# A change to a kernel

A Trainium2 kernel in raw Bass. Each change is traced through the code before it is run; then its result is given, and at the end why.

## The inputs

From the reference program:

~~~python
kernel_name = 'mk_adaln_attn_ffn_d1_seqx_r8_8a01f5'
~~~

The reference program's inputs, by name, type and shape:

~~~text
x: float32 [64, 32, 512]
itok_B_0_15: int32 [64]
itok_B_0_7: int32 [64]
L0_cond_weights: float32 [16, 32, 32]
L0_attn_Wq: float32 [512, 512]
L0_attn_Wk: float32 [128, 512]
L0_attn_Wv: float32 [128, 512]
L0_attn_Wo: float32 [512, 512]
L0_cond2_W: float32 [512, 512]
L0_cond2_Wr: float32 [8, 512]
L0_cond2_A: float32 [8, 16, 512]
L0_cond2_B: float32 [8, 512, 16]
L0_ffn_W: float32 [512, 512]
L0_ffn_bias: float32 [512]
L0_ffn_A: float32 [16, 16, 512]
L0_ffn_Bf: float32 [16, 512, 16]
L0_ffn_coeffs: float32 [16]
L0_ffn_scales: float32 [16]
~~~

## The kernel

This version passes the check below. Parts that the changes do not touch are left out, as marked.

~~~python
from contextlib import ExitStack
import concourse.bass as bass
from concourse import mybir
import numpy as np
P = 128
NSEQ, S, D = 64, 32, 512
SEQ_PER_TILE = P // S
TILES = NSEQ // SEQ_PER_TILE
PAIRS = TILES // 2
HKV, REP, HD = 8, 4, 16
C = D // P
QKV = D + 2 * HKV * HD
E2, R2 = 8, 16
EF = 16
ROUT = E2 * R2 + E2
FW = ROUT + D
HALF = 320
FW_ROW = 704
OUT_A = HALF - ROUT
NUMBERS = HALF + P
SCALES = 4
HALF_UPDATE = 2 * D + SCALES
LANG_BIAS = 5.0
SCALING = 2.0
MASKED = -1.0e30
CHOOSE_STEPS, GATE_STEPS = 3, 8
# ... lines 27 to 33 left out
K_COS, K_SIN, K_MASK, K_IOTA, K_GROUP, K_ID = np.cumsum([0, S, S, S, E2, HKV]).tolist()
# ... lines 35 to 38 left out
UNIT = 2 * HKV * S
def program(nc, x, xT, cond, lang, wcond, wqkv, wo, w2b2, a2r, wf, afbf, bias, consts, out):
# ... lines 41 to 44 left out
    with ctx:
# ... lines 46 to 54 left out
        cos = const[:, K_COS:K_COS + S]
        sin = const[:, K_SIN:K_SIN + S]
        mask = const[:, K_MASK:K_MASK + S]
        iota = const[:, K_IOTA:K_IOTA + E2]
        group = const[:, K_GROUP:K_GROUP + HKV]
# ... lines 60 to 64 left out
        w2b2_hi, w2b2_lo = pair_of("w2b2", [P, C, D + E2 * R2])
        wfull = sb("wfull", [P, C, D])
        wfull_hi, wfull_lo = pair_of("wfull", [P, C, D])
        QT_hi, QT_lo = pair_of("QT", [P, 2 * SEQ_PER_TILE, REP, S])
        ghT_hi, ghT_lo = pair_of("ghT", [P, P])
        rowmax = sb("rowmax", [P, 2, 2 * HKV])
        rowsum = sb("rowsum", [P, 2, 2 * HKV])
        rowinv = sb("rowinv", [P, 2, 2 * HKV])
        ids = sb("ids", [P, TILES], I32)
        hT_hi, hT_lo = pair_of("hT", [P, C, 2, P])
        Kbd_hi, Kbd_lo = pair_of("Kbd", [P, 2, HKV, P])
        oT_hi, oT_lo = pair_of("oT", [P, REP, 2, SEQ_PER_TILE, S])
        fw_hi, fw_lo = pair_of("fw", [P, C, FW_ROW])
        bc_hi, bc_lo = pair_of("bc", [P, D])
        a2r_sb = sb("a2r_sb", [P, C, ROUT])
# ... lines 80 to 84 left out
        w2b2_raw = sb("w2b2_raw", [P, C, D + E2 * R2])
        wo_raw = w2b2_raw[:, :, 0:D]
        bias_sb = w2b2_raw[:, 2, 0:D]
# ... lines 88 to 100 left out
        att = wqkv_raw[:, 2:4, 0:UNIT].rearrange("p a (g k) -> p a g k", k=S)
# ... lines 102 to 107 left out
        idsf = sb("idsf", [P, TILES])
        lbias = wqkv_raw[:, 0, UNIT:UNIT + TILES * E2].rearrange("p (t e) -> p t e", t=TILES)
        logits = sb("logits", [P, E2])
        top8 = sb("top8", [P, E2])
        idx8 = sb("idx8", [P, E2], U32)
        idxf = sb("idxf", [P, 2])
        gs = sb("gs", [P, 8])
        first = sb("first", [P, E2])
        second = sb("second", [P, E2])
        gates = sb("gates", [P, E2])
# ... lines 118 to 121 left out
        b_out0 = pb("b_out0", [P, 512])
        b_out1 = pb("b_out1", [P, 512])
        b_s = pb("b_s", [P, 512])
# ... lines 125 to 127 left out
        numbers = b_out0[:, NUMBERS:NUMBERS + E2]
        second_beside = b_out0[:, NUMBERS + E2:NUMBERS + 2 * E2]
# ... lines 130 to 134 left out
        def product_banks(p):
            return [b_s, b_mix] if p == PAIRS - 1 else b_q
        def probs_bank(u):
            return b_pt if u % 2 == 0 else b_s
        def output_banks(p, t):
            return b_q if t == 0 and p >= PAIRS - 2 else b_out
        def update_bank(m):
            return [b_out0, b_out1, b_s, b_pt][m]
# ... lines 143 to 147 left out
            return x1_odd if p % 2 else x1_even
        def ghT_parts(p, t):
            return (ghT_hi_last, ghT_lo_last) if (p, t) == (PAIRS - 1, 1) else (ghT_hi, ghT_lo)
        def gated_columns(p, t):
            return output_banks(p, t)[0][:, HALF:HALF + P]
        names = """const_in cond_in wf_in w2_in wo_in a2r_in bias_in zeroed wkv_h wkv_l wq_h wq_l wq_l_pool wo_h wo_l
# ... lines 154 to 160 stand in the diff
        w_first = [sem("w_first_pool"), sem("w_first_sync")]
        wq_in = [sem(f"wq_in{half}") for half in range(2)]
        update_in = [sem(f"update_in{e}") for e in range(2)]
        x_in = [sem(f"x_in{t}") for t in range(2)]
        w_in = [sem(f"w_in{t}") for t in range(2)]
        v_scr = [sem(f"v_scr{t}") for t in range(2)]
        v_in = [sem(f"v_in{t}") for t in range(2)]
        stored = [sem(f"stored{t}") for t in range(2)]
        def pair(k):
            return 0 <= k < PAIRS
        def unit(k, u):
            return UNITS * k + u
        def w2b2_part(early, half):
            return slice(2 * half, 2 * half + 2), slice(0, EARLY) if early else slice(EARLY, D + E2 * R2)
        def first_condition(engine, b):
            at = SEQ_PER_TILE + b
            which = engine.value_load(cond_sb[0:1, at:at + 1], min_val=0, max_val=15)
            engine.dma_start(wbd[S * b:S * b + S, 1, S * b:S * b + S],
# ... lines 179 to 181 left out
        def _(sp):
# ... lines 183 to 187 left out
            def load_condition(n, t, b):
                at = 8 * n + 4 * t + b
                which = sp.value_load(cond_sb[0:1, at:at + 1], min_val=0, max_val=15)
                sp.dma_start(wbd[S * b:S * b + S, t, S * b:S * b + S],
# ... lines 192 to 197 left out
            def spread_v(n, t):
# ... lines 199 to 204 left out
                for g in range(4):
                    dst = Vbd[S * g:S * g + S, t, :, :, HD * g:HD * g + HD]
                    sp.dma_start(dst.rearrange("p b h d -> p (b h) d"), src[:, :, g, :]).then_inc(v_in[t], 16)
# ... lines 208 to 213 left out
            def store(p, t):
                sp.wait_ge(sm["y_sb"], 2 * (2 * p + t) + 2)
                sp.dma_start(out_t[2 * p + t], y[:, t, :]).then_inc(stored[t], 16)
            def load_bias():
                sp.wait_ge(sm["wo_l"], 2)
                sp.wait_ge(sm["wo_l_dve"], 2)
                sp.dma_start(bias_sb, bias.rearrange("(a n) -> a n", a=1).broadcast_to([P, D])
                             ).then_inc(sm["bias_in"], 16)
            def load_residual(p):
                if p > 0:
                    sp.wait_ge(sm["x1_sum"], 2 * p)
# ... lines 225 to 261 left out
            for k in range(PAIRS - 1):
                body(k)
            store(PAIRS - 3, 1)
            load_residual(PAIRS - 1)
            store(PAIRS - 2, 0)
            store(PAIRS - 2, 1)
            store(PAIRS - 1, 0)
            store(PAIRS - 1, 1)
            for t in range(2):
                sp.wait_ge(stored[t], 16 * PAIRS)
                sp.wait_ge(v_scr[t], 16 * PAIRS)
        @block.gpsimd
        def _(pool):
# ... lines 275 to 280 left out
            def subtract(dst, full, high, signal):
                nc.gpsimd.tensor_tensor(dst, full, high.bitcast(F32), ALU.subtract).then_inc(signal, 1)
            def shift(k, u):
                pool.wait_ge(sm["maxed"], unit(k, u) + 1)
                m = rowmax[:, u % 2, :].unsqueeze(2).broadcast_to([P, 2 * HKV, S])
                nc.gpsimd.tensor_tensor(att[:, u % 2], att[:, u % 2], m, ALU.subtract).then_inc(sm["shifted"], 1)
            def normalise(k, u):
                pool.wait_ge(sm["inverted"], unit(k, u) + 1)
                r = rowinv[:, u % 2, :].unsqueeze(2).broadcast_to([P, 2 * HKV, S])
                nc.gpsimd.tensor_tensor(att[:, u % 2], att[:, u % 2], r, ALU.mult).then_inc(sm["normed"], 1)
            def rope_sum(n, j):
# ... lines 292 to 294 left out
                elif n > 0 or j > 1:
                    pool.wait_ge(sm["qT_l"], 2 * n + j - 1)
                width = 2 * P if j == 0 else 4 * P
                dst = k_sum if j == 0 else q_sum
                by_cos, by_sin = rope_scratch(n, j)
                nc.gpsimd.tensor_tensor(dst[:, :], by_cos[:, 0:width], by_sin[:, 0:width],
                                        ALU.add).then_inc(sm["roped"], 1)
# ... lines 302 to 304 left out
            def q_low(n, j):
                pool.wait_ge(sm["qT_h"], 2 * n + j)
                rows = slice(2 * (j - 1), 2 * j)
                subtract(QT_lo[:, :, rows, :], q_sum[:, :].rearrange("p (r b s) -> p b r s", r=2, s=S),
                         QT_hi[:, :, rows, :], sm["qT_l"])
            def k_blocks_low(n, t, h):
                pool.wait_ge(sm["kT_l"], n + 1)
                if n > 0 and t == 1:
                    pool.wait_ge(sm["scored"], unit(n - 1, UNITS - 1) + 1)
                heads = slice(h * HKV // 2, (h + 1) * HKV // 2)
                shape = [P, HKV // 2, P]
                nc.gpsimd.tensor_tensor(Kbd_lo[:, t, heads, :], kT_lo[:, t, :].unsqueeze(1).broadcast_to(shape),
                                        group[:, heads].unsqueeze(2).broadcast_to(shape),
                                        ALU.mult).then_inc(sm["kbd_l"], 1)
            def x1_low(p, h):
                hi, lo = x1_parts(p)
                pool.wait_ge(sm["x1_h"], 2 * p + h + 1)
                subtract(lo[:, 2 * h:2 * h + 2, :], x1[:, 2 * h:2 * h + 2, :], hi[:, 2 * h:2 * h + 2, :], sm["x1_l"])
            def wo_low(c):
                pool.wait_ge(sm["wo_h"], c + 1)
                subtract(wo_lo[:, c, :], wo_raw[:, c, :], wo_hi[:, c, :], sm["wo_l"])
# ... lines 326 to 328 left out
            def router_low():
                pool.wait_ge(sm["a2r_h"], 1)
                subtract(fw_lo[:, :, 0:ROUT], a2r_sb[:, :, :], fw_hi[:, :, 0:ROUT], sm["a2r_l"])
# ... lines 332 to 335 left out
            def body(k):
                n = k + 1
                if k == 0:
                    k_blocks_low(n, 0, 0)
                    shift(k, 2)
                    rope_sum(n, 1)
# ... lines 342 to 350 stand in the diff
                    x1_low(k - 1, 1)
                    normalise(k, 2)
                    rope_sum(n, 0)
                    shift(k, 3)
                    k_low(n)
                    k_blocks_low(n, 0, 0)
# ... lines 357 to 360 left out
                    k_blocks_low(n, 0, 1)
# ... lines 362 to 370 left out
                k_blocks_low(n, 1, 0)
                k_blocks_low(n, 1, 1)
                if k == 0:
                    x1_low(k, 0)
            wq_low(2)
            wq_low(3)
# ... lines 377 to 387 stand in the diff
            k_blocks_low(0, 1, 1)
            normalise(0, 0)
            shift(0, 1)
            wo_low(0)
            normalise(0, 1)
            rope_sum(1, 0)
            k_low(1)
            wo_low(1)
            for k in range(PAIRS - 1):
                body(k)
            q = PAIRS - 1
# ... lines 399 to 405 left out
        def _(act):
# ... lines 407 to 411 left out
            for b in range(SEQ_PER_TILE // 2, SEQ_PER_TILE):
                which = act.value_load(cond_sb[0:1, b:b + 1], min_val=0, max_val=15)
                act.dma_start(wbd[S * b:S * b + S, 0, S * b:S * b + S],
                              wcond[bass.ds(which, 1)].rearrange("a c d -> (a c) d")).then_inc(w_in[0], 16)
            act.dma_start(wqkv_raw[:, :, D:QKV], wqkv[:, :, D:QKV]).then_inc(wkv_in, 16)
            for half in range(2):
                rows = slice(2 * half, 2 * half + 2)
# ... lines 419 to 421 left out
            def wkv_high(half):
                act.wait_ge(wkv_in, 16)
                rows = slice(2 * half, 2 * half + 2)
# ... lines 425 to 447 left out
            def q_high(n, j):
                act.wait_ge(sm["roped"], 3 * n + j + 1)
                if n > 0 and j == 1:
                    act.wait_ge(sm["scored"], unit(n - 1, UNITS - 1) + 1)
                nc.scalar.copy(QT_hi[:, :, 2 * (j - 1):2 * j, :],
                               q_sum[:, :].rearrange("p (r b s) -> p b r s", r=2, s=S)).then_inc(sm["qT_h"], 1)
            def k_blocks_high(n, h):
# ... lines 455 to 458 left out
                for g in range(h * HKV // 2, (h + 1) * HKV // 2):
                    last = nc.scalar.activation(Kbd_hi[:, :, g, :], kT_hi[:, :, :].bitcast(F32), ACT.Identity,
                                                scale=group[:, g:g + 1])
                last.then_inc(sm["kbd_h"], 1)
# ... lines 463 to 477 left out
            def x1_high(p, h):
                act.wait_ge(sm["x1_sum"], 2 * p + h + 1)
                nc.scalar.copy(x1_parts(p)[0][:, 2 * h:2 * h + 2, :], x1[:, 2 * h:2 * h + 2, :]).then_inc(sm["x1_h"], 1)
            def gate_exp(p, t):
                act.wait_ge(sm["gate_steps"], GATE_STEPS * (2 * p + t) + 2)
                nc.scalar.activation(gs[:, 1:2], top8[:, 0:1], ACT.Exp, bias=top8[:, 1:2], scale=-1.0
                                     ).then_inc(sm["gate_exp"], 1)
                act.wait_ge(sm["gate_steps"], GATE_STEPS * (2 * p + t) + CHOOSE_STEPS)
                nc.scalar.copy(idxf[:, :], idx8[:, 0:2]).then_inc(sm["gate_exp"], 1)
            def gh_high(p, t):
                act.wait_ge(sm["ghT"], 2 * p + t + 1)
                nc.scalar.copy(ghT_parts(p, t)[0][:, :], gated_columns(p, t)).then_inc(sm["ghT_h"], 1)
# ... lines 490 to 496 left out
            def router_high():
                act.wait_ge(sm["a2r_in"], 16)
                nc.scalar.copy(fw_hi[:, :, 0:ROUT], a2r_sb[:, :, :]).then_inc(sm["a2r_h"], 1)
            def fused_high(m):
# ... lines 501 to 504 left out
                dst = fw_hi[:, m, ROUT:FW] if m < C else bc_hi[:, :]
                nc.scalar.copy(dst, fused_bank(m)[:, :]).then_inc(sm["fused_h"], 1)
            def body(k):
# ... lines 508 to 518 left out
                if k == 0:
                    o_high(k, 0)
                    exps(k, 2)
                    q_high(n, 1)
# ... lines 523 to 526 left out
                else:
# ... lines 528 to 533 left out
                    q_high(n, 1)
                if pair(p):
                    gate_exp(p, 0)
                value_copy(n)
                probs_T_copy(k, 2)
                if k == 0:
                    probs_T_copy(k, 3)
                    q_high(n, 2)
                    o_high(k, 1)
# ... lines 543 to 551 stand in the diff
                    o_high(k, 1)
                if k == 0:
                    fused_high(C)
                exps(n, 0)
                exps(n, 1)
                x1_high(k, 0)
                if pair(p) and k < PAIRS - 2:
                    gate_exp(p, 1)
# ... lines 560 to 577 left out
            q_high(0, 1)
# ... lines 579 to 583 left out
            q_high(0, 2)
# ... lines 585 to 594 left out
            for k in range(PAIRS - 1):
                body(k)
            q, p = PAIRS - 1, PAIRS - 2
# ... lines 598 to 600 left out
            gate_exp(p - 1, 1)
# ... lines 602 to 605 left out
            gate_exp(p, 0)
# ... lines 607 to 610 left out
            gate_exp(p, 1)
# ... lines 612 to 614 left out
            gate_exp(q, 0)
            gate_exp(q, 1)
# ... lines 617 to 619 left out
        def _(dve):
            def low(dst, full, high, signal):
                nc.vector.tensor_tensor(dst, full, high.bitcast(F32), ALU.subtract).then_inc(signal, 1)
# ... lines 623 to 625 left out
            def rope(n, j):
# ... lines 627 to 637 left out
                elif n > 1 and j == 2:
                    dve.wait_ge(sm["roped"], 3 * n + 1)
                elif n > 0 or j > 0:
# ... lines 641 to 644 left out
                def spread(a):
                    return a[:, 0:S * runs].rearrange("p (b s) -> p b s", s=S)
                src = spread(rope_bank(j))
                by_cos, by_sin = rope_scratch(n, j)
                low_rows, high_rows = slice(0, P // 2), slice(P // 2, P)
                nc.vector.tensor_tensor(spread(by_cos), src, cos.unsqueeze(1).broadcast_to([P, runs, S]),
                                        ALU.mult).then_inc(sm["rope_terms"], 1)
                for to, of in ((low_rows, high_rows), (high_rows, low_rows)):
                    nc.vector.tensor_tensor(spread(by_sin)[to], src[of],
                                            sin[to].unsqueeze(1).broadcast_to([P // 2, runs, S]),
                                            ALU.mult).then_inc(sm["rope_terms"], 1)
            def add_mask(k, u):
                dve.wait_ge(sm["scored"], unit(k, u) + 1)
                nc.vector.tensor_tensor(att[:, u % 2], b_s[:, :].rearrange("p (g k) -> p g k", k=S),
                                        mask.unsqueeze(1).broadcast_to([P, 2 * HKV, S]),
                                        ALU.add).then_inc(sm["masked"], 1)
            def row_max(k, u):
                dve.wait_ge(sm["masked"], unit(k, u) + 1)
                nc.vector.tensor_reduce(rowmax[:, u % 2, :], att[:, u % 2], AX.X, ALU.max).then_inc(sm["maxed"], 1)
            def row_sums(k, u):
                dve.wait_ge(sm["expd"], unit(k, u) + 1)
                nc.vector.tensor_reduce(rowsum[:, u % 2, :], att[:, u % 2], AX.X, ALU.add).then_inc(sm["summed"], 1)
# ... lines 667 to 673 left out
            def add_residual(p, h):
                dve.wait_ge(sm["wo_done"], 2 * p + h + 1)
                dve.wait_ge(sm["xres_in"], 16 * (p + 1))
                nc.vector.tensor_tensor(x1[:, 2 * h:2 * h + 2, :], product_banks(p)[h].rearrange("p (c n) -> p c n", c=2),
                                        xres[:, 2 * h:2 * h + 2, :], ALU.add).then_inc(sm["x1_sum"], 1)
            def x1_low_last(p):
                dve.wait_ge(sm["x1_h"], 2 * p + 2)
                hi, lo = x1_parts(p)
                low(lo[:, 2:4, :], x1[:, 2:4, :], hi[:, 2:4, :], sm["x1_l_last"])
            def gate_counters(start):
                done = [start]
                def count(instruction):
                    done[0] = done[0] + 1
                    instruction.then_inc(sm["gate_steps"], 1)
                def step(instruction):
                    count(instruction)
                    dve.wait_ge(sm["gate_steps"], done[0])
                return count, step
            def language_biases():
                dve.wait_ge(sm["ids_in"], 16)
                dve.wait_ge(sm["const_in"], 16)
                dve.wait_ge(sm["wkv_l"], 2)
                nc.vector.tensor_copy(idsf[:, :], ids[:, :]).then_inc(sm["biased"], 1)
                dve.wait_ge(sm["biased"], 2)
                nc.vector.tensor_tensor(lbias[:, :, :], idsf[:, :].unsqueeze(2).broadcast_to([P, TILES, E2]),
# ... lines 699 to 707 stand in the diff
            def choose_experts(p, t):
# ... lines 709 to 715 stand in the diff
                count, step = gate_counters(GATE_STEPS * (2 * p + t) + CHOOSE_STEPS)
                dve.wait_ge(sm["gate_exp"], 2 * (2 * p + t) + 2)
                own_bank = output_banks(p, t) is b_out
                choices, other = (numbers, second_beside) if own_bank else (iota, second[:, :])
                count(nc.vector.tensor_scalar(first[:, :], choices, idxf[:, 0:1], None, ALU.is_equal))
                count(nc.vector.tensor_scalar(other, choices, idxf[:, 1:2], None, ALU.is_equal))
                step(nc.vector.tensor_scalar(gs[:, 2:3], gs[:, 1:2], 1.0 / SCALING, 1.0 / SCALING, ALU.mult, ALU.add))
                count(nc.vector.reciprocal(gs[:, 3:4], gs[:, 2:3]))
                count(nc.vector.scalar_tensor_tensor(out=gates[:, :], in0=other, scalar=gs[:, 1:2],
                                                     in1=first[:, :], op0=ALU.mult, op1=ALU.add))
            def gate_hidden(p, t):
                low_bank = output_banks(p, t)[0]
                dve.wait_ge(sm["gate_steps"], GATE_STEPS * (2 * p + t + 1))
                if p > 0 or t > 0:
                    dve.wait_ge(sm["ghT"], 2 * p + t)
                nc.vector.scalar_tensor_tensor(out=gh[:, :].rearrange("p (e r) -> p e r", e=E2),
                                               in0=low_bank[:, 0:E2 * R2].rearrange("p (e r) -> p e r", e=E2),
                                               scalar=gs[:, 3:4], in1=gates[:, :].unsqueeze(2).broadcast_to([P, E2, R2]),
                                               op0=ALU.mult, op1=ALU.mult).then_inc(sm["gated"], 1)
            def gh_low(p, t):
                dve.wait_ge(sm["ghT_h"], 2 * p + t + 1)
                hi, lo = ghT_parts(p, t)
                low(lo[:, :], gated_columns(p, t), hi[:, :], sm["ghT_l"])
            def finish(p, t):
                if (p, t) == (0, 0):
                    dve.wait_ge(sm["bias_in"], 16)
                dve.wait_ge(sm["fin2"], 2 * p + t + 1)
                if p > 0:
                    dve.wait_ge(stored[t], 16 * p)
                banks = output_banks(p, t)
# ... lines 746 to 751 stand in the diff
                    dve.wait_ge(sm["wf_in"], 16)
                dve.wait_ge(sm["wprod"], m + 1)
                nc.vector.tensor_tensor(update_bank(m)[:, :], update_bank(m)[:, :], wfull[:, m, :],
                                        ALU.add).then_inc(sm["wfull_sum"], 1)
            def full_low(m):
                dve.wait_ge(sm["wfull_h"], m + 1)
                low(wfull_lo[:, m, :], update_bank(m)[:, :], wfull_hi[:, m, :], sm["wfull_l"])
            def add_identity(m):
                dve.wait_ge(sm["wprod"], C + m + 1)
                block_m = fused_bank(m)[:, P * m:P * m + P]
                nc.vector.tensor_tensor(block_m, block_m, ident, ALU.add).then_inc(sm["fused_sum"], 1)
            def fused_low(m):
                dve.wait_ge(sm["fused_h"], m + 1)
                if m < C:
                    low(fw_lo[:, m, ROUT:FW], fused_bank(m)[:, :], fw_hi[:, m, ROUT:FW], sm["fused_l"])
                else:
                    low(bc_lo[:, :], fused_bank(m)[:, :], bc_hi[:, :], sm["fused_l"])
            def scale_updates():
                dve.wait_ge(update_in[0], 16)
                nc.vector.tensor_tensor(weight[:, :], scales[:, 0, :], scales[:, 1, :], ALU.mult).then_inc(sm["scaled"], 1)
                dve.wait_ge(sm["scaled"], 1)
                for e in range(2):
                    dve.wait_ge(update_in[e], 16)
                    nc.vector.tensor_scalar(bf_sb[e], bf_sb[e], weight[:, e:e + 1], None,
                                            ALU.mult).then_inc(sm["scaled"], 1)
# ... lines 777 to 780 left out
            def wo_low(c):
                dve.wait_ge(sm["wo_h"], c + 1)
                low(wo_lo[:, c, :], wo_raw[:, c, :], wo_hi[:, c, :], sm["wo_l_dve"])
            def wkv_low(half):
                dve.wait_ge(sm["wkv_h"], half + 1)
                rows = slice(2 * half, 2 * half + 2)
                low(wqkv_lo[:, rows, D:QKV], wqkv_raw[:, rows, D:QKV], wqkv_hi[:, rows, D:QKV], sm["wkv_l"])
            def wq_low(c):
                dve.wait_ge(sm["wq_h"], c + 1)
                low(wqkv_lo[:, c, 0:D], wqkv_raw[:, c, 0:D], wqkv_hi[:, c, 0:D], sm["wq_l"])
            def body(k):
                n, p = k + 1, k - 1
                if pair(k - 2):
                    gh_low(k - 2, 1)
# ... lines 795 to 800 stand in the diff
                if pair(k - 2):
                    finish(k - 2, 1)
                o_low(k, 0)
# ... lines 804 to 811 stand in the diff
                    rope(n, 0)
                    add_mask(k, 3)
                    row_max(k, 3)
                    rope(n, 1)
                if k == 0:
                    rope(n, 2)
                row_sums(k, 3)
                row_inverses(k, 3)
# ... lines 820 to 829 stand in the diff
                    gate_hidden(p, 0)
                if pair(p):
                    gh_low(p, 0)
                if k > 0 and pair(n + 1):
                    mix_low(n + 1, 0)
                o_low(k, 1)
# ... lines 836 to 838 left out
                row_max(n, 0)
                add_mask(n, 1)
                if pair(p):
                    finish(p, 0)
                row_max(n, 1)
# ... lines 844 to 846 left out
                row_inverses(n, 0)
                add_residual(k, 0)
                row_sums(n, 1)
                row_inverses(n, 1)
                if pair(p) and k < PAIRS - 2:
                    choose_experts(p, 1)
# ... lines 853 to 858 stand in the diff
            mix_low(0, 0)
            wq_low(0)
            mix_low(0, 1)
            wq_low(1)
            full_weight(0)
            full_weight(1)
# ... lines 865 to 878 left out
            add_identity(1)
            w2b2_low(False, 1)
            add_mask(0, 0)
            row_max(0, 0)
            fused_low(1)
            mix_low(1, 1)
# ... lines 885 to 892 stand in the diff
            rope(1, 0)
            for k in range(PAIRS - 1):
                body(k)
            q, p = PAIRS - 1, PAIRS - 2
            choose_experts(p - 1, 1)
# ... lines 898 to 900 left out
            row_max(q, 2)
            gh_low(p - 1, 1)
            add_mask(q, 3)
            row_max(q, 3)
            row_sums(q, 2)
            row_inverses(q, 2)
            finish(p - 1, 1)
# ... lines 908 to 916 left out
            finish(p, 0)
# ... lines 918 to 922 left out
            finish(p, 1)
            x1_low_last(q)
            choose_experts(q, 0)
            weigh_experts(q, 0)
            gate_hidden(q, 0)
            choose_experts(q, 1)
            weigh_experts(q, 1)
            gate_hidden(q, 1)
# ... lines 931 to 937 stand in the diff
                for c, (sh, sl, mh, ml) in enumerate(chunks):
                    for n, (a, b) in enumerate(((sh, mh), (sh, ml), (sl, mh))):
                        last = nc.tensor.matmul(dst, a, b, start=(first and c == 0 and n == 0),
                                                stop=(final and c == len(chunks) - 1 and n == 2))
                return last
            def mix(n, t):
                pe.wait_ge(x_in[t], 16 * (n + 1))
                if (n, t) == (0, 1):
                    pe.wait_ge(w_first[0], 48)
                    pe.wait_ge(w_first[1], 16)
                else:
                    pe.wait_ge(w_in[t], 64 * (n + 1 - t))
                if n > 0:
                    pe.wait_ge(sm["hT_l"], 2 * n + t)
                for c in range(C):
                    last = nc.tensor.matmul(mix_bank(n, t)[:, P * c:P * c + P], xt[:, t, P * c:P * c + P], wbd[:, t, :],
                                            start=True, stop=True)
                last.then_inc(sm["mixed"], 1)
            def project(n, dst, at):
                for c in range(C):
                    if n == 0 and at == D:
                        pe.wait_ge(sm["wkv_l"], c // 2 + 1)
                    if n == 0 and at == 0:
# ... lines 961 to 964 left out
                    cols = slice(at, at + P)
                    last = split_product(dst, [(wqkv_hi[:, c, cols], wqkv_lo[:, c, cols],
                                                hT_hi[:, c].rearrange("p t n -> p (t n)"),
                                                hT_lo[:, c].rearrange("p t n -> p (t n)"))], c == 0, c == C - 1)
                return last
            def project_kv(n):
                pe.wait_ge(sm["hT_l"], 2 * n + 2)
                if n > 1:
                    pe.wait_ge(sm["x1_sum"], 2 * (n - 2) + 1)
                elif n == 1:
# ... lines 975 to 977 left out
            def project_q_part(n, j, half):
                if half == 0 and j == 2:
                    pe.wait_ge(sm["rope_terms"], 9 * n + 3)
                elif half == 0 and n > 1:
                    pe.wait_ge(sm["x1_sum"], 2 * (n - 2) + 2)
                last = project(n, rope_bank(j)[:, 2 * P * half:2 * P * half + 2 * P], P * (2 * (j - 1) + half))
                if half == 1:
                    last.then_inc(sm["q_done"], 1)
# ... lines 986 to 988 left out
            def transpose_v(n):
# ... lines 990 to 992 left out
                else:
                    pe.wait_ge(sm["oT_l"], 2 * (n - 1) + 1)
                for t in range(2):
                    last = nc.tensor.transpose(b_o[:, P * t:P * t + P], vT[:, P * t:P * t + P], ident)
                last.then_inc(sm["vT"], 1)
# ... lines 998 to 1007 stand in the diff
                    pe.wait_ge(sm["pT_sb"], unit(k, u))
                else:
                    pe.wait_ge(sm["masked"], unit(k, u))
# ... lines 1011 to 1020 stand in the diff
                if unit(k, u) == 0:
                    pe.wait_ge(sm["wfull_l"], C)
                elif u % 2 == 0:
                    pe.wait_ge(sm["pT_sb"], unit(k, u) - 1)
                for b in range(2):
                    for h in range(2):
                        at = HKV * b + 4 * h
                        last = nc.tensor.transpose(probs_bank(u)[:, P * (2 * b + h):P * (2 * b + h) + P],
                                                   att[:, u % 2, at:at + 4].rearrange("p g k -> p (g k)"), ident)
                last.then_inc(sm["pT"], 1)
            def values(k, u):
                t = u // 2
                pe.wait_ge(sm["pT_sb"], unit(k, u) + 1)
                if u % 2 == 0:
                    pe.wait_ge(v_in[t], 64 * (k + 1))
                    pe.wait_ge(sm["v_out"], min(k + t + 1, PAIRS))
                    if k > 0 or t > 0:
                        pe.wait_ge(sm["oT_l"], 2 * k + t)
                for b in range(2):
                    at = 2 * (u % 2) + b
                    for h in range(2):
                        last = nc.tensor.matmul(b_o[64 * h:64 * h + 64, P * at:P * at + P], Vbd[:, t, at, h, :],
                                                PTs[:, u % 2, b, h, :], start=True, stop=True)
                last.then_inc(sm["pv"], 1)
            def output_projection(p, c):
                if p == PAIRS - 1:
                    if c == 0:
                        pe.wait_ge(sm["pT_sb"], unit(p, UNITS - 1) + 1)
                    if c == 2:
                        pe.wait_ge(sm["hT_l"], TILES)
                elif c == 0:
# ... lines 1052 to 1060 left out
                last = split_product(product_banks(p)[c // 2][:, 256 * (c % 2):256 * (c % 2) + 256], o)
                if c % 2:
                    last.then_inc(sm["wo_done"], 1)
            def output_part(p, t, h, part):
                tile = 2 * p + t
                if t == 0 and h == 0:
                    if part == 0:
                        if p < PAIRS - 1:
                            pe.wait_ge(sm["x1_sum"], 2 * p + 2)
                        if p == 0:
                            pe.wait_ge(sm["fused_l"], C + 1)
                            pe.wait_ge(sm["a2r_l"], 1)
                    if p == PAIRS - 1 and part == 1:
                        pe.wait_ge(sm["x1_l_last"], 1)
                    else:
                        pe.wait_ge(sm["x1_l"], 2 * p + part + 1)
                if part == 0:
                    if p == PAIRS - 1 or (p, t) == (PAIRS - 2, 1):
                        pe.wait_ge(sm["y_sb"], 2 * (tile - 2) + h + 1)
                    elif tile > 0 and p < PAIRS - 2:
                        pe.wait_ge(sm["y_sb"], 2 * (tile - 1) + h + 1)
                hi, lo = x1_parts(p)
                tok, cols = slice(P * t, P * t + P), slice(HALF * h, HALF if h == 0 else FW)
                last = split_product(output_banks(p, t)[h][:, 0:cols.stop - cols.start],
                                     [(hi[:, c, tok], lo[:, c, tok], fw_hi[:, c, cols], fw_lo[:, c, cols])
                                      for c in (2 * part, 2 * part + 1)], part == 0, part == 1)
                if h == 0 and part == 1:
                    last.then_inc(sm["fin"], 1)
            def output_layers(p, t, h):
                output_part(p, t, h, 0)
                output_part(p, t, h, 1)
            def transpose_gated(p, t):
                pe.wait_ge(sm["gated"], 2 * p + t + 1)
                nc.tensor.matmul(gated_columns(p, t), gh[:, :], ident, start=False, stop=True, is_transpose=True,
# ... lines 1095 to 1107 stand in the diff
                    pe.wait_ge(update_in[e], 16)
                    pe.wait_ge(sm["scaled"], 2 + e)
                last = nc.tensor.matmul(update_bank(m)[:, :], af_sb[e][:, P * m:P * m + P], bf_sb[e],
                                        start=(e == 0), stop=(e == 1), skip_group_check=True)
                if e == 1:
                    last.then_inc(sm["wprod"], 1)
            def fused_product(m):
# ... lines 1115 to 1118 left out
                cols = slice(P * m, P * m + P)
                for c in range(C):
# ... lines 1121 to 1128 left out
                    last = split_product(fused_bank(m)[:, :], [(w2b2_hi[:, c, cols], w2b2_lo[:, c, cols], wfull_hi[:, c, :],
                                                               wfull_lo[:, c, :])], c == 0, c == C - 1)
                last.then_inc(sm["wprod"], 1)
            def body(k):
# ... lines 1133 to 1136 left out
                if k == 1:
                    mix(n, 1)
# ... lines 1139 to 1141 left out
                if k > 1:
                    mix(n, 1)
# ... lines 1144 to 1146 left out
                if pair(k - 2):
                    add_experts(k - 2, 1)
# ... lines 1149 to 1154 left out
                else:
# ... lines 1156 to 1159 left out
                    output_layers(p, 0, 0)
                    if pair(n + 1):
                        output_layers(p, 0, 1)
                transpose_v(n)
                probs_T(k, 2)
                if k == PAIRS - 2:
                    output_part(p, 0, 1, 0)
# ... lines 1167 to 1173 stand in the diff
                values(k, 2)
# ... lines 1175 to 1182 stand in the diff
                output_projection(k, 1)
                if pair(p) and pair(n + 1):
                    output_layers(p, 1, 0)
                    output_layers(p, 1, 1)
                output_projection(k, 2)
                output_projection(k, 3)
# ... lines 1189 to 1196 left out
            mix(0, 0)
            mix(0, 1)
# ... lines 1199 to 1204 left out
            mix(1, 0)
            fused_product(0)
            fused_product(1)
            mix(1, 1)
# ... lines 1209 to 1212 left out
            for k in range(PAIRS - 1):
                body(k)
            q, p = PAIRS - 1, PAIRS - 2
            output_layers(p - 1, 1, 0)
            probs_T(q, 0)
            output_part(p - 1, 1, 1, 0)
            probs_T(q, 1)
            output_part(p - 1, 1, 1, 1)
# ... lines 1221 to 1229 stand in the diff
            probs_T(q, 2)
            output_part(p, 1, 0, 1)
            probs_T(q, 3)
            output_part(p, 1, 1, 0)
            transpose_gated(p, 0)
            values(q, 2)
            values(q, 3)
            add_experts(p, 0)
            output_part(p, 1, 1, 1)
# ... lines 1239 to 1243 left out
            add_experts(p, 1)
            output_part(q, 0, 0, 0)
            output_part(q, 1, 0, 0)
            output_part(q, 0, 0, 1)
            output_part(q, 1, 0, 1)
            output_layers(q, 0, 1)
            transpose_gated(q, 0)
            output_layers(q, 1, 1)
            transpose_gated(q, 1)
            add_experts(q, 0)
            add_experts(q, 1)
_OUT = (NSEQ, S, D)
def kernel(x, itok_B_0_15, itok_B_0_7, L0_cond_weights, L0_attn_Wq, L0_attn_Wk, L0_attn_Wv, L0_attn_Wo,
           L0_cond2_W, L0_cond2_Wr, L0_cond2_A, L0_cond2_B, L0_ffn_W, L0_ffn_bias, L0_ffn_A, L0_ffn_Bf,
           L0_ffn_coeffs, L0_ffn_scales):
    import concourse.bacc as _bacc
    from concourse.bass_utils import run_bass_kernel_spmd as _run
    def chunked(w, n=C):
        return np.ascontiguousarray(np.asarray(w).reshape(n, P, -1).transpose(1, 0, 2))
    x = np.ascontiguousarray(x)
    q_rows = np.asarray(L0_attn_Wq).reshape(HKV, REP, HD, D).transpose(1, 0, 2, 3).reshape(D, D)
    k_rows = np.asarray(L0_attn_Wk)
    halves = (HKV, 2, HD // 2, D)
    q_rows = q_rows.reshape(REP, *halves).transpose(0, 2, 1, 3, 4).reshape(D, D)
    k_rows = k_rows.reshape(halves).transpose(1, 0, 2, 3).reshape(HKV * HD, D)
    qkv_rows = np.concatenate([q_rows, k_rows, np.asarray(L0_attn_Wv)], 0)
    o_cols = np.asarray(L0_attn_Wo).reshape(D, HKV, REP, HD).transpose(2, 1, 3, 0).reshape(D, D)
    a2 = np.asarray(L0_cond2_A).reshape(E2 * R2, D)
    a2r = np.concatenate([a2, np.asarray(L0_cond2_Wr)], 0).T
    b2 = np.asarray(L0_cond2_B).transpose(1, 0, 2).reshape(D, E2 * R2)
    bf = np.asarray(L0_ffn_Bf).transpose(0, 2, 1).reshape(EF * 16, D)
    lang = np.asarray(itok_B_0_7).reshape(PAIRS, 2, SEQ_PER_TILE, 1)
    lang = np.broadcast_to(lang, (PAIRS, 2, SEQ_PER_TILE, S)).reshape(TILES, P).T
    inv = (1.0 / 10000.0 ** (np.arange(0, HD, 2, dtype=np.float32) / np.float32(HD))).astype(np.float32)
    ang = np.outer(np.arange(S, dtype=np.float32), inv)
    c, s_ = np.cos(ang), np.sin(ang)
    consts = np.zeros((P, K_ALL), np.float32)
    consts[:, K_COS:K_COS + S] = np.tile(c.T, (2 * HKV, 1))
    consts[:, K_SIN:K_SIN + S] = np.concatenate([np.tile(-s_.T, (HKV, 1)), np.tile(s_.T, (HKV, 1))], 0)
    consts[:, K_MASK:K_MASK + S] = np.tile(np.triu(np.full((S, S), MASKED, np.float32), 1), (REP, 1))
    consts[:, K_IOTA:K_IOTA + E2] = np.arange(E2)
    consts[:, K_GROUP:K_GROUP + HKV] = np.tile(np.repeat(np.eye(HKV), HD // 2, 0), (2, 1))
# ... lines 1286 to 1289 left out
    given = {
        "x": x,
        "xT": np.ascontiguousarray(x.reshape(NSEQ * S, D).T),
# ... lines 1293 to 1314 left out
~~~

## The check

Each version is built for the chip and then run in the instruction-level simulator with its race detector on. The run must end, and the outputs must be finite and agree with the reference within bounds. A version can fail by a data race, a semaphore race, a deadlock, NaN or inf, wrong values, a read of memory that it has not written, or a refusal by the build. The simulator fills memory that was never written with NaN and refuses most reads of bytes that still belong to an earlier tile.

## Change 1, to the kernel above

~~~diff
--- before.py
+++ after.py
@@ -154,7 +154,7 @@
             scaled wprod wfull_sum wfull_h wfull_l w2b2_h w2b2_l w2b2_l_dve fused_sum fused_h fused_l a2r_h a2r_l
             mixed hT_h hT_l q_done kv_done rope_terms roped v_copied vT v_out qT_h qT_l kT_h kT_l kbd_h kbd_l
             scored masked maxed shifted expd summed inverted normed pT pT_sb pv oT_h oT_l
-            wo_done x1_sum x1_h x1_l fin gate_steps gate_exp gated ghT ghT_h ghT_l fin2 y_sb
+            wo_done x1_sum x1_h x1_l fin gate_steps gate_exp gated ghT ghT_h ghT_l fin2 fin2_half y_sb
             xres_in ids_in biased x1_l_last w2_rest wo_l_dve"""
         sm = {n: sem(n) for n in names.split()}
         wkv_in = sem("wkv_in")
@@ -342,9 +342,9 @@
                     shift(k, 3)
                     normalise(k, 2)
                     q_low(n, 1)
+                    k_blocks_low(n, 0, 1)
                     normalise(k, 3)
                     rope_sum(n, 2)
-                    k_blocks_low(n, 0, 1)
                     q_low(n, 2)
                 else:
                     shift(k, 2)
@@ -377,11 +377,11 @@
             w2b2_low()
             rope_sum(0, 0)
             k_low(0)
+            k_blocks_low(0, 0, 0)
             rope_sum(0, 1)
-            k_blocks_low(0, 0, 0)
+            k_blocks_low(0, 0, 1)
             q_low(0, 1)
             rope_sum(0, 2)
-            k_blocks_low(0, 0, 1)
             q_low(0, 2)
             k_blocks_low(0, 1, 0)
             shift(0, 0)
@@ -543,9 +543,10 @@
                     mix_high(n + 1, 0)
                 else:
                     probs_T_copy(k, 3)
-                    q_high(n, 2)
                 if pair(p):
                     gh_high(p, 0)
+                if k > 0:
+                    q_high(n, 2)
                 if k > 0:
                     if pair(n + 1):
                         mix_high(n + 1, 0)
@@ -699,9 +700,6 @@
                                         iota.unsqueeze(1).broadcast_to([P, TILES, E2]),
                                         ALU.is_equal).then_inc(sm["biased"], 1)
                 dve.wait_ge(sm["biased"], 3)
-                nc.vector.tensor_scalar(lbias[:, :, :], lbias[:, :, :], LANG_BIAS, None,
-                                        ALU.mult).then_inc(sm["biased"], 1)
-                dve.wait_ge(sm["biased"], 4)
             def place_numbers():
                 dve.wait_ge(sm["fused_l"], C)
                 nc.vector.tensor_copy(numbers, iota).then_inc(sm["biased"], 1)
@@ -709,7 +707,8 @@
                 low_bank = output_banks(p, t)[0]
                 count, step = gate_counters(GATE_STEPS * (2 * p + t))
                 dve.wait_ge(sm["fin"], 2 * p + t + 1)
-                step(nc.vector.tensor_tensor(logits[:, :], low_bank[:, E2 * R2:ROUT], lbias[:, 2 * p + t, :], ALU.add))
+                step(nc.vector.scalar_tensor_tensor(out=logits[:, :], in0=lbias[:, 2 * p + t, :], scalar=LANG_BIAS,
+                                                    in1=low_bank[:, E2 * R2:ROUT], op0=ALU.mult, op1=ALU.add))
                 step(nc.vector.max(top8[:, :], logits[:, :]))
                 count(nc.vector.max_index(idx8[:, :], top8[:, :], logits[:, :]))
             def weigh_experts(p, t):
@@ -746,6 +745,15 @@
                 nc.vector.tensor_tensor(y[:, t, 0:OUT_A], banks[0][:, ROUT:HALF], bias_sb[:, 0:OUT_A],
                                         ALU.add).then_inc(sm["y_sb"], 1)
                 nc.vector.tensor_tensor(y[:, t, OUT_A:D], banks[1][:, 0:FW - HALF], bias_sb[:, OUT_A:D],
+                                        ALU.add).then_inc(sm["y_sb"], 1)
+            def finish_last(p, t):
+                dve.wait_ge(sm["fin2_half"], 1)
+                dve.wait_ge(stored[t], 16 * p)
+                banks = output_banks(p, t)
+                nc.vector.tensor_tensor(y[:, t, OUT_A:D], banks[1][:, 0:FW - HALF], bias_sb[:, OUT_A:D],
+                                        ALU.add).then_inc(sm["y_sb"], 1)
+                dve.wait_ge(sm["fin2"], 2 * p + t + 1)
+                nc.vector.tensor_tensor(y[:, t, 0:OUT_A], banks[0][:, ROUT:HALF], bias_sb[:, 0:OUT_A],
                                         ALU.add).then_inc(sm["y_sb"], 1)
             def full_weight(m):
                 if m == 0:
@@ -795,6 +803,7 @@
                 if k > 0:
                     mix_low(n, 1)
                 if k == 0:
+                    wo_low(2)
                     rope(n, 1)
                 add_mask(k, 2)
                 row_max(k, 2)
@@ -804,8 +813,6 @@
                 if k == 0:
                     add_mask(k, 3)
                     row_max(k, 3)
-                    wo_low(2)
-                    wo_low(3)
                 row_sums(k, 2)
                 row_inverses(k, 2)
                 if k > 0:
@@ -820,10 +827,10 @@
                 if k > 0:
                     rope(n, 2)
                 if k == 0:
+                    wo_low(3)
                     add_identity(3)
                     fused_low(3)
                     place_numbers()
-                    language_biases()
                 if pair(p):
                     choose_experts(p, 0)
                     weigh_experts(p, 0)
@@ -853,6 +860,8 @@
                     weigh_experts(p, 1)
                     gate_hidden(p, 1)
                 add_residual(k, 1)
+                if k == 0:
+                    language_biases()
             scale_updates()
             wkv_low(0)
             wkv_low(1)
@@ -885,8 +894,8 @@
             row_sums(0, 0)
             row_inverses(0, 0)
             add_mask(0, 1)
+            row_max(0, 1)
             add_identity(2)
-            row_max(0, 1)
             fused_low(2)
             row_sums(0, 1)
             row_inverses(0, 1)
@@ -931,7 +940,7 @@
             gh_low(q, 0)
             gh_low(q, 1)
             finish(q, 0)
-            finish(q, 1)
+            finish_last(q, 1)
         @block.tensor
         def _(pe):
             def split_product(dst, chunks, first=True, final=True):
@@ -998,10 +1007,9 @@
             def scores(k, u):
                 t = u // 2
                 if u % 2 == 0:
-                    pe.wait_ge(sm["kbd_l"], 2 * (2 * k + t + 1))
                     if t == 0:
                         pe.wait_ge(sm["kbd_h"], 2 * k + 2)
-                        pe.wait_ge(sm["qT_l"], 2 * k + 2)
+                        pe.wait_ge(sm["qT_h"], 2 * k + 2)
                 if unit(k, u) == 0:
                     pe.wait_ge(sm["wfull_l"], 3)
                 elif u % 2 == 0:
@@ -1011,10 +1019,16 @@
                 for b in range(2):
                     at = 2 * (u % 2) + b
                     keys = slice(S * at, S * at + S)
-                    last = split_product(b_s[:, HKV * S * b:HKV * S * b + HKV * S],
-                                         [(QT_hi[:, 4 * t + at].rearrange("p r s -> p (r s)"),
-                                           QT_lo[:, 4 * t + at].rearrange("p r s -> p (r s)"),
-                                           Kbd_hi[:, t, :, keys], Kbd_lo[:, t, :, keys])])
+                    dst = b_s[:, HKV * S * b:HKV * S * b + HKV * S]
+                    q_hi = QT_hi[:, 4 * t + at].rearrange("p r s -> p (r s)")
+                    q_lo = QT_lo[:, 4 * t + at].rearrange("p r s -> p (r s)")
+                    nc.tensor.matmul(dst, q_hi, Kbd_hi[:, t, :, keys], start=True, stop=False)
+                    if u % 2 == 0 and b == 0:
+                        pe.wait_ge(sm["kbd_l"], 2 * (2 * k + t + 1))
+                    nc.tensor.matmul(dst, q_hi, Kbd_lo[:, t, :, keys], start=False, stop=False)
+                    if u == 0 and b == 0:
+                        pe.wait_ge(sm["qT_l"], 2 * k + 2)
+                    last = nc.tensor.matmul(dst, q_lo, Kbd_hi[:, t, :, keys], start=False, stop=True)
                 last.then_inc(sm["scored"], 1)
             def probs_T(k, u):
                 pe.wait_ge(sm["normed"], unit(k, u) + 1)
@@ -1095,13 +1109,16 @@
                                  skip_group_check=True).then_inc(sm["ghT"], 1)
             def add_experts(p, t):
                 banks = output_banks(p, t)
-                pe.wait_ge(sm["ghT_l"], 2 * p + t + 1)
                 hi, lo = ghT_parts(p, t)
-                for n, (a, b) in enumerate(((hi, bc_hi), (hi, bc_lo), (lo, bc_hi))):
-                    nc.tensor.matmul(banks[0][:, ROUT:HALF], a[:, :], b[:, 0:OUT_A], start=False, stop=(n == 2),
-                                     skip_group_check=True)
-                    last = nc.tensor.matmul(banks[1][:, 0:FW - HALF], a[:, :], b[:, OUT_A:D], start=False, stop=(n == 2),
-                                            skip_group_check=True)
+                pe.wait_ge(sm["ghT_h"], 2 * p + t + 1)
+                for h, to, of in ((1, slice(0, FW - HALF), slice(OUT_A, D)), (0, slice(ROUT, HALF), slice(0, OUT_A))):
+                    for n, (a, b) in enumerate(((hi, bc_hi), (hi, bc_lo), (lo, bc_hi))):
+                        if h == 1 and n == 2:
+                            pe.wait_ge(sm["ghT_l"], 2 * p + t + 1)
+                        last = nc.tensor.matmul(banks[h][:, to], a[:, :], b[:, of], start=False, stop=(n == 2),
+                                                skip_group_check=True)
+                    if h == 1 and (p, t) == (PAIRS - 1, 1):
+                        last.then_inc(sm["fin2_half"], 1)
                 last.then_inc(sm["fin2"], 1)
             def update_product(m, e):
                 if m == 0:
@@ -1167,7 +1184,7 @@
                 probs_T(k, 3)
                 if k == PAIRS - 2:
                     output_part(p, 0, 1, 1)
-                elif k > 0:
+                else:
                     mix(n + 1, 0)
                 if pair(p):
                     transpose_gated(p, 0)
@@ -1175,8 +1192,6 @@
                 values(k, 3)
                 if pair(p):
                     add_experts(p, 0)
-                if k == 0:
-                    mix(n + 1, 0)
                 scores(n, 0)
                 output_projection(k, 0)
                 scores(n, 1)
@@ -1221,9 +1236,10 @@
             values(q, 0)
             values(q, 1)
             scores(q, 2)
-            output_layers(p, 0, 0)
+            output_part(p, 0, 0, 0)
             transpose_gated(p - 1, 1)
             scores(q, 3)
+            output_part(p, 0, 0, 1)
             add_experts(p - 1, 1)
             output_layers(p, 0, 1)
             output_part(p, 1, 0, 0)
~~~

### Trace

1. The hunks, in order:
- Names: adds semaphore `fin2_half`.
- Pool `body(0)`: `k_blocks_low(1,0,1)` moves before `normalise(0,3)` and `rope_sum(1,2)` (Kbd_lo, `kbd_l`).
- Pool prologue: `k_blocks_low(0,0,0)` and `(0,0,1)` move earlier.
- Act body: for k > 0, `q_high(n,2)` moves behind `gh_high(p,0)`.
- DVE `language_biases`: the multiply by 5 and its `biased` increment and wait go; `choose_experts` uses `scalar_tensor_tensor` on lbias and PSUM.
- `finish_last`: reads bank 1 first, then bank 0.
- DVE `body(0)`: `wo_low(2)` goes earlier, `wo_low(3)` later, `language_biases` to the end.
- DVE prologue: `row_max(0,1)` goes before `add_identity(2)`.
- PE `scores`: waits go between the three matmuls.
- PE `add_experts`: bank 1 first, `ghT_h` then `ghT_l`.
- PE body: `mix(2,0)` goes before `values(0,2)`. PE tail: `output_layers(6,0,0)` is split.

2. Kbd_lo on Pool. The increments stay in the order (0,0),(0,1),(1,0),(1,1), so 2(2k+t+1) still means both halves of tile t. Can `k_blocks_low(1,0,1)` overwrite t=0 while `scores(0,1)` reads it? `shift(0,1)` ran in the Pool prologue behind `maxed` >= 2, which needs `masked` 2 and `scored` 2. Closed. In the prologue, `kT_l` >= 1 is met by `k_low(0)`, just ahead. `group` comes from const; `rope_sum(0,0)` needs the DVE rope products, which read cos from the same tile.

3. Act order for k > 0. `gh_high(p,0)` waits `ghT` >= 2p+1, from `transpose_gated(p,0)`, which sits behind `probs_T(k,3)` and `mix(n+1,0)` on PE. Could either need `q_high(n,2)`? Pool `q_low(n,2)` now waits longer. Were `normalise(k,3)` behind it, PE would stall; but Act's `probs_T_copy(k,3)` preceded `q_high(n,2)` already in the passing code, so `normalise(k,3)` cannot be behind `q_low(n,2)`.
The `gated` count needs DVE `rope(n,2)`, `choose_experts`, `weigh_experts` and Act's `gate_exp(p,0)`, which precedes `value_copy`. `rope(n,2)` waits `roped` 3n+1 and printed PE work, not qT_h of j=2. `mix(n+1,0)` waits `hT_l` >= 2(n+1), met by `mix_low(n,1)` near the top of the DVE body. For k=6, `output_part(5,0,1,1)` has no such wait. No cycle. Count 2n+2 is still reached by j=1, then j=2.

4. Biases. `place_numbers` brings `biased` to 1, the copy to 2, the comparison to 3; the waits are 2 and 3. No printed wait asks for 4. The first reader is `choose_experts(0,0)` in `body(1)`, after the DVE queue passed the wait for 3. The value is lbias*5 + logits, the same arithmetic. in0 is SBUF and in1 is PSUM: one tensor input from PSUM, which the Trainium skill's PSUM page allows. Both are [128,8]. lbias occupies columns 512 to 639 of chunk 0, outside att (chunks 2 and 3), and `wkv_l` >= 2 is still waited before the write.

5. Does the later `language_biases` uncover `place_numbers`? It writes b_out0 columns 448 to 455. PE writes that bank next for output in `output_part(0,0,0,0)`, behind `x1_sum` >= 2. The second `add_residual` is issued on DVE after `place_numbers`, and the skill gives VectorE a strict FIFO queue; no `biased` wait lies between them now. With in-order completion the bank is free. The later reads of `numbers` by DVE follow the waits for `biased` 2 and 3. Closed, with slight reliance on FIFO completion.

6. `wo_low(2)` on DVE now waits `wo_h` >= 3 before `rope(1,1)`. Act's `q_high(1,1)` waits `roped` 5, which needs `rope(1,1)`. If Act issued its third wo copy after `q_high(1,1)`, this would be a cycle. The wo_high call sites are left out, so this stays an open risk with no printed fault. `wo_low(3)` later delays `load_bias` and the output projection, both satisfiable: everything before it on DVE needs `scores(0,3)`, `exps(0,3)` and q parts. `wo_l_dve` still totals 2.

7. DVE prologue: `row_max(0,1)` needs `masked` 2, incremented by the preceding `add_mask`. `add_identity(2)` only moves later by one finite instruction.

8. `scores`. The first matmul reads QT_hi and Kbd_hi; `qT_h` >= 2k+2 and `kbd_h` >= 2k+2 cover both tiles. Kbd_lo is first read after the `kbd_l` wait at b=0 of u=0 and u=2; u=1 and u=3 follow. QT_lo is first read after `qT_l` >= 2k+2 at u=0. Does writing b_s sooner collide? For u=0, k>0, `pT_sb` >= 4k covers the copy of `probs_T(k-1,3)` out of b_s. For unit 0, `wfull_l` >= 3 covers `full_low(2)`. Odd u waits `masked`. The order start, middle, stop equals `split_product`. QT_lo is overwritten by `q_low(n,1)` only after `qT_h`, whose Act copy waited for `scored` 4n. Closed.

9. `add_experts`. DVE `gh_low` reads columns 320 to 447 of bank 0 while PE may now write. PE's first two matmuls go to bank 1, and `ghT_l` is waited before the third, hence before any bank 0 write. ghT_lo is first read in that third matmul. ghT_hi is covered by `ghT_h`. Next-tile overwrites follow the next `transpose_gated`, behind `add_experts` in PE order, or use the `_last` pair. Different banks do not collide.

10. Last tile. `fin2_half` is incremented once, on the third bank 1 matmul. DVE reads b_out1 while PE writes b_out0: separate banks. `fin2` >= 16 then covers bank 0. `stored[1]` >= 112 is seven stores, the last being `store(6,1)`. `y_sb` reaches 32, which `store(7,1)` requires, after both halves.

11. `mix(2,0)` at k=0. `hT_l` >= 4 is met by `mix_low(1,1)` in the DVE prologue, so earlier mix results are consumed. Does SP deliver x and conditions for n=2 before anything that waits for `values(0,2)`? The SP body is left out; for k > 0 the same position already runs. `mix_bank` and `fused_bank` are left out, so overlap with a late fused product cannot be tested. Act reads the result after `o_high(0,1)`, with no reverse need. The moved call still runs once for k=0 and once for each of k=1..5.

12. PE tail. `output_part(6,0,0,1)` writes b_q; `transpose_gated(5,1)` between the parts writes b_out0. The bits of an open group in another bank are untouched. `scores(7,3)` writes b_s. `x1_l` >= 14 is still waited before part 1. Closed.

13. Weighing. No printed line yields a fault. The riskiest new access is PE writing an output bank while DVE subtracts from ghT columns; it is closed by the bank 1 first order and `pe.wait_ge(sm["ghT_l"], 2 * p + t + 1)`. What remains is a possible deadlock through left-out Act or SP order for `wo_low(2)` and `mix(2,0)`. The forecast is a pass.

Verdict before the run: it passes the check (chance of passing: 82 in 100).

### Result

The version passed the check.

## Why change 1 passed

A near version failed with a data race:

~~~text
PsumBankConflict: PSUM bank conflict (core 0): PE WRITE(b_out0) and the earlier DVE READ(b_out0) both use PSUM bank 3, partitions 0-31, and nothing orders them: the earlier instruction is DVE instruction #112 and engine PE is only synchronized with DVE instructions through #111.
Prior Instruction I-2369 : DVE TensorTensor wait:S[ghT_h]>=1 out=[dt.float32r@ghT_lo_set:[[128, 128], [1, 128]]] in=[dt.float32@b_out0_set+320:[[512, 128], [1, 128]], dt.float32@ghT_hi_set:[[128, 128], [1, 128]]] op=AluOpType.subtract  update:S[ghT_l]++1
[cut]
~~~

From that version to this one (the hunks that bear on the fault; 5 others are left out):

~~~diff
--- before.py
+++ after.py
@@ -1107,23 +1110,15 @@
             def add_experts(p, t):
                 banks = output_banks(p, t)
+                hi, lo = ghT_parts(p, t)
                 pe.wait_ge(sm["ghT_h"], 2 * p + t + 1)
-                hi, lo = ghT_parts(p, t)
-                for n, (a, b) in enumerate(((hi, bc_hi), (hi, bc_lo), (lo, bc_hi))):
-                    if n == 2:
-                        pe.wait_ge(sm["ghT_l"], 2 * p + t + 1)
-                    nc.tensor.matmul(banks[0][:, ROUT:HALF], a[:, :], b[:, 0:OUT_A], start=False, stop=(n == 2),
-                                     skip_group_check=True)
-                    last = nc.tensor.matmul(banks[1][:, 0:FW - HALF], a[:, :], b[:, OUT_A:D], start=False, stop=(n == 2),
-                                            skip_group_check=True)
+                for h, to, of in ((1, slice(0, FW - HALF), slice(OUT_A, D)), (0, slice(ROUT, HALF), slice(0, OUT_A))):
+                    for n, (a, b) in enumerate(((hi, bc_hi), (hi, bc_lo), (lo, bc_hi))):
+                        if h == 1 and n == 2:
+                            pe.wait_ge(sm["ghT_l"], 2 * p + t + 1)
+                        last = nc.tensor.matmul(banks[h][:, to], a[:, :], b[:, of], start=False, stop=(n == 2),
+                                                skip_group_check=True)
+                    if h == 1 and (p, t) == (PAIRS - 1, 1):
+                        last.then_inc(sm["fin2_half"], 1)
                 last.then_inc(sm["fin2"], 1)
-            def add_last_experts(p, t):
-                pe.wait_ge(sm["ghT_l"], 2 * p + t + 1)
-                hi, lo = ghT_parts(p, t)
-                halves = ((slice(ROUT, HALF), slice(0, OUT_A)), (slice(0, FW - HALF), slice(OUT_A, D)))
-                for bank, (to, of) in zip(output_banks(p, t), halves):
-                    for n, (a, b) in enumerate(((hi, bc_hi), (hi, bc_lo), (lo, bc_hi))):
-                        last = nc.tensor.matmul(bank[:, to], a[:, :], b[:, of], start=False, stop=(n == 2),
-                                                skip_group_check=True)
-                    last.then_inc(sm["fin2_last"], 1)
             def update_product(m, e):
                 if m == 0:
~~~

The easiest break is `add_experts`. The change weakens its opening wait from `ghT_l` to `ghT_h`. At that point DVE's `gh_low` may still be reading `gated_columns(p, t)`, columns 320 to 447 of `banks[0]`, the bank that receives 184 of the product's 512 columns.

The new loop keeps this right by taking `h == 1` first. Its first two matmuls write only `banks[1]` and, of the pair `hi`, `lo`, read only `hi`. Then `if h == 1 and n == 2:` waits for `ghT_l`, before `lo` is read and before any write to `banks[0]`.

The near version had the same early `ghT_h` wait, but each n wrote `banks[0]` before `banks[1]`, with `ghT_l` waited only at n == 2. The message names DVE's subtract of `b_out0_set+320` into `ghT_lo_set`, waiting `ghT_h` >= 1: that is `gh_low(0, 0)`. The printed part gives the PE write no instruction id, but in `add_experts` only the n = 0 and n = 1 matmuls write `banks[0]` ahead of the `ghT_l` wait, and n = 0 comes first. PE was synchronized only through DVE #111, and the subtract is #112.

The columns differ (writes at 136 to 319, reads at 320 to 447), but both the message and the Trainium skill's page on PSUM go by bank and 32-partition quadrant, not by address.

The last tile is also ordered: `fin2_half` releases only the read of `banks[1]`, and `fin2` >= 16 releases `banks[0]`.

The trace in hindsight. The forecast was right. Step 9 decided it: it placed the `ghT_l` wait before the third matmul "hence before any bank 0 write", which is exactly what the near version lacked. Step 10 closed the last tile.



Steps 6 and 11 left doubts on left-out lines: the place of the third wo copy on Act relative to `q_high(1, 1)`, the SP order behind `mix(2, 0)`, and a possible overlap of `mix_bank` with `fused_bank`. The pass settles these for the simulator: no deadlock and no race arose. Step 5's reliance on DVE completion order raised no report either. None of this was run on a chip.

To carry over. When a wait is moved inside a group of matmuls so that some start earlier, list the PSUM banks those early matmuls write, and check that no other engine can still be reading any of them, even at disjoint columns.
